# A change to a kernel

A Trainium2 kernel in Tile. Each change is traced through the code before it is run; then its result is given, and at the end why.

## The inputs

The reference program's inputs, by name, type and shape:

~~~text
L0_attn_x: float32 [2, 2048, 512]
L0_attn_Wq: float32 [512, 2048]
L0_attn_Wk: float32 [512, 2048]
L0_attn_Wv: float32 [512, 2048]
L0_attn_Wa: float32 [512, 16]
L0_attn_ba: float32 [16]
L0_attn_Wb: float32 [512, 16]
L0_attn_bb: float32 [16]
L0_attn_Wg: float32 [512, 2048]
L0_attn_Wo: float32 [2048, 512]
L0_attn_qcw: float32 [2048, 4]
L0_attn_qcb: float32 [2048]
L0_attn_kcw: float32 [2048, 4]
L0_attn_kcb: float32 [2048]
L0_attn_vcw: float32 [2048, 4]
L0_attn_vcb: float32 [2048]
L0_attn_ln_w: float32 [128]
L0_attn_ln_b: float32 [128]
L0_ffn_topk_idx: int32 [2, 256, 4]
L0_ffn_topk_weight: float32 [2, 256, 4]
L0_ffn_gate_weight: float32 [16, 352, 512]
L0_ffn_up_weight: float32 [16, 352, 512]
L0_ffn_down_weight: float32 [16, 512, 352]
~~~

## The kernel

This version passes the check below. Parts that the changes do not touch are left out, as marked.

~~~python
from contextlib import ExitStack
from functools import partial
import concourse.bass as bass
import concourse.tile as tile
from concourse import mybir
from concourse._compat import with_exitstack
F32 = mybir.dt.float32
I32 = mybir.dt.int32
AF = mybir.ActivationFunctionType
E = mybir.EngineType
ALU = mybir.AluOpType
PSUM = bass.MemoryType.PSUM
DRAM = bass.MemoryType.DRAM
P = 128
NB, T, HID = 2, 2048, 512
H, D, KS = 16, 128, 4
# ... lines 17 to 22 stand in the diff
HG = 2
NP = H // HG
NHC = HG * NC
Q = 32
NQ = C // Q
NE, FI, TOPK, NFT = 16, 352, 4, 512
FT = [(0, 128), (128, 128), (256, 96)]
FC = NFT // P
NT = NFT * TOPK // P + NE - 1
EPS = 1e-5
DW = C + 1
K_LE, K_LT, K_GT, K_ONE, K_COL = range(5)
N_CONST = 5
@with_exitstack
def block_kernel(ctx, tc, x, wq, wk, wv, wg, wo, wa, wb, ba, bb, par, consts,
                 topk_idx, topk_w, ew0, ew1, ew2, ewd0, ewd1, out):
# ... lines 39 to 50 stand in the diff
    prm = cp.tile([P, 3 * H * (KS + 1) + 2], F32)
    nc.sync.dma_start(out=prm, in_=par)
    def tap(p, h, j):
        o = (p * H + h) * KS + j
        return prm[:, o:o + 1]
    def cbias(p, h):
        o = 3 * H * KS + p * H + h
        return prm[:, o:o + 1]
# ... lines 59 to 62 left out
    second = cp.tile([P, 1], F32)
# ... lines 64 to 69 left out
    bt = {}
    tw = cp.tile([P, FC * TOPK], F32)
    pos = cp.tile([P, FC * TOPK], I32)
    wrow = cp.tile([P, NT], I32)
# ... lines 74 to 80 stand in the diff
              for p in range(NP)] for b in range(NB)]
    bt_d = dp.tile([P, NC, H], F32, name="bt_d")
    oT_d = [[dp.tile([P, H, C], F32, name=f"oT_d{b}_{c}") for c in range(NC)] for b in range(NB)]
    y_d = dp.tile([NT * P, HID], F32, name="y_d")
    xn_d = dp.tile([NFT, HID], F32, name="xn_d")
    k_d = [[dp.tile([HG, P, BLK], F32, name=f"k_d{u}_{k}") for k in range(NBK)]
           for u in range(NB * NP)]
    aT_d = [dp.tile([P, NHC, C], F32, name=f"aT_d{u}") for u in range(NB * NP)]
    X_d = [dp.tile([2, HG, NQ, NC, Q * Q], F32, name=f"X_d{u}") for u in range(NB * NP)]
# ... lines 90 to 112 stand in the diff
    def load_w(pool, tag, w, h0, name):
        t = pool.tile([P, NKT, HG * D], F32, tag=tag, name=name, bufs=1)
        nc.sync.dma_start(out=t, in_=w[:, h0 * D:(h0 + HG) * D].rearrange("(k p) f -> p k f", p=P))
        return t
    def proj_part(ps, w, h, xt, ks):
# ... lines 118 to 127 stand in the diff
    def load_wk(u):
        if u < NB * NP and u not in wks:
            wks[u] = load_w(ap, "wk", wk, u % NP * HG, f"wk{u}")
    rows = {}
    def ask(u, blk, h):
        if u < NB * NP:
            rows[u, blk, h] = row = ap.tile([P, CB * DW], F32, tag="row", name="row")
            nc.sync.dma_start(
                out=row, in_=a_d[u // NP][u % NP * HG + h, blk * CB * DW:(blk + 1) * CB * DW]
                .partition_broadcast(P))
    def dec_start(u, blk, h):
        dec = ap.tile([P, CB, DW], F32, tag="decA", name="decA", bufs=2)
        for c in range(CB):
            ci, hh = blk * CB + c, u % NP * HG + h
            nc.scalar.activation(dec[:, c, :], unit, AF.Identity, scale=bt[u // NP][:, ci, hh:hh + 1])
        return dec
    def dec_run(dec, u, blk, h):
        flat, n = dec.rearrange("p c j -> p (c j)"), CB * DW
        i = nc.vector.tensor_tensor_scan(flat, rows.pop((u, blk, h)), flat, 0.0, ALU.mult, ALU.add)
        nc.sync.dma_start(out=dec_d[u // NP][u % NP][blk][:, h * n:(h + 1) * n], in_=flat)
        m = blk * HG + h + 1
        ask(u + m // (NBK * HG), m // HG % NBK, m % HG)
        return i
    def scores(ps, kt):
        for c in range(CB):
            a = kt[:, c * C:(c + 1) * C]
            nc.tensor.matmul(ps[:, c * C:(c + 1) * C], lhsT=a, rhs=a, start=True, stop=True)
    def put_a(ps, dec, u, blk, h):
        aT = ap.tile([P, CB, C], F32, tag="aTf", name="aTf", bufs=2)
        nc.vector.scalar_tensor_tensor(
            aT, ps.rearrange("p (c j) -> p c j", c=CB), -1.0 / D, dec[:, :, 0:C], ALU.mult, ALU.mult)
        o = h * NC + blk * CB
        nc.sync.dma_start(out=aT_d[u][:, o:o + CB, :], in_=aT)
    def begin_keys(u):
        load_wk(u)
        if u == NP:
            bt[1] = beta_of()
            nc.sync.dma_start(out=bt[1], in_=bt_d)
    def inverses(u):
        Y = ap.tile([P, Q, Q], F32, tag="Y", name="Y")
# ... lines 168 to 174 left out
        for j in range(1, Q - 1):
# ... lines 176 to 178 left out
            col, row = Y[:, 0:j, j:j + 1], Y[:, j:j + 1, j + 1:]
# ... lines 180 to 187 left out
        X = ap.tile([P, Q, Q], F32, tag="X", name="X")
        nc.gpsimd.tensor_copy(X, Y.rearrange("p j i -> p i j"))
        for s, t in enumerate((X, Y)):
            nc.sync.dma_start(out=X_d[u][s].rearrange("h g c e -> (h g c) e"),
# ... lines 192 to 209 stand in the diff
    blocks = [(u, blk) for u in range(NB * NP) for blk in range(NBK)]
# ... lines 211 to 217 stand in the diff
        if u not in ws:
            ws[u] = [load_w(bp, tag, w, u % NP * HG, f"{tag}{u}") for tag, w in WS]
        decs = bp.tile([P, HG, CB, DW], F32, tag="decB", name="decB")
        nc.sync.dma_start(
            out=decs, in_=dec_d[b][u % NP][blk].rearrange("p (h c j) -> p h c j", h=HG, c=CB))
        kt = bp.tile([P, HG, BLK], F32, tag="k", name="k")
        nc.sync.dma_start(out=kt, in_=k_d[u][blk].rearrange("h p t -> p h t"))
        qt = bp.tile([P, HG, BLK], F32, tag="q", name="q")
        qg = bp.tile([P, HG, BLK], F32, tag="qg", name="qg")
        have[n] = (decs, kt, qt, qg, [None] * HG, [])
    def load_ops(n):
        u, blk = blocks[n]
        op = ops[n % 2]
        for h in range(HG):
            hc = slice(h * NC + blk * CB, h * NC + (blk + 1) * CB)
            cc = slice(blk * CB, (blk + 1) * CB)
            def put(k, row, a, q=Q):
                nc.sync.dma_start(out=op[k][row:row + q, :, row:row + q], in_=a)
            def block(form, g):
                return X_d[u][form, h, g, cc, :].rearrange("c (i j) -> i c j", j=Q)
            for pr in range(2):
                lo, hi, row = 2 * pr, 2 * pr + 1, 64 * h + Q * (1 - pr)
                put("a32", row, aT_d[u][lo * Q:hi * Q, hc, hi * Q:(hi + 1) * Q])
                put("ihi", row, block(1, hi))
                nc.sync.dma_start(out=op["ilo"][row:row + Q], in_=block(0, lo))
            for g in range(2):
                row = 64 * h + Q * g
                col = Q * (2 - g)
                nc.sync.dma_start(out=op["top"][row:row + Q, :, col:col + Q], in_=block(0, g))
                put("bot", 64 * h + Q * g, block(1, 2 + g))
            put("a64", 64 * h, aT_d[u][0:64, hc, 64:C], 64)
    def gate_tile(n):
        g = have[n][-1]
# ... lines 251 to 270 stand in the diff
            return
# ... lines 272 to 280 stand in the diff
        if p == 0:
            nc.scalar.activation(qt[:, h, :], cv, AF.Silu)
            yield
            nc.gpsimd.tensor_tensor(qg[:, h, :], qt[:, h, :], gin, ALU.mult)
        else:
            vs[h] = bp.tile([P, BLK], F32, tag="v", name="v", bufs=4)
            nc.scalar.activation(vs[h], cv, AF.Silu)
    def key_item(u, blk, h, xts, later=None):
        b = u // NP
# ... lines 290 to 303 stand in the diff
        yield
        conv_sum(raw, cv, 1, h0 + h)
        yield
        kt = ap.tile([P, BLK], F32, tag="kf", name="kf", bufs=2)
        nc.scalar.activation(kt, cv, AF.Silu)
# ... lines 309 to 321 stand in the diff
                pass
    opp = ctx.enter_context(tc.tile_pool(name="ops", bufs=1))
    ops += [{k: opp.tile([P, CB, n], F32, tag=f"{k}{i}", name=f"{k}_{i}")
             for k, n in (("a32", C), ("ilo", Q), ("ihi", C), ("top", 3 * Q), ("bot", C), ("a64", C))}
# ... lines 326 to 329 left out
    with ExitStack() as es:
        pre = es.enter_context(tc.tile_pool(name="pre", bufs=1))
        cstf = pre.tile([P, N_CONST * P + 1], F32, tag="cst", name="cst")
        wab = pre.tile([P, NKT, 2 * H], F32, tag="wab", name="wab")
        nc.sync.dma_start(out=wab[:, :, 0:H], in_=wa.rearrange("(k p) h -> p k h", p=P))
        nc.sync.dma_start(out=wab[:, :, H:], in_=wb.rearrange("(k p) h -> p k h", p=P))
        bab = pre.tile([P, 2 * H], F32, tag="bab", name="bab")
# ... lines 337 to 342 stand in the diff
        def fetch(b, g):
            for i, tag in enumerate(("q", "qg")):
                t = bp.tile([P, 2, HID], F32, tag=tag, name="xin")
                for c in range(g * CB + 2 * i, g * CB + 2 * i + 2):
                    xins[b, c] = t[:, c % 2, :]
                    nc.sync.dma_start(out=xins[b, c], in_=x[b, c * C:(c + 1) * C, :])
        def moments(b, g):
            mv = np_.tile([P, CB, 2], F32, tag="mv", name="mv")
# ... lines 351 to 356 left out
            rs = np_.tile([P, CB], F32, tag="rs", name="rs")
# ... lines 358 to 367 left out
        def turned(b, c):
            g, i = divmod(c, CB)
            if b > 0:
                if i % 2 == 0:
                    xts[b, c] = half("xt", [P, NKT, 2 * C])
                else:
                    xts[b, c] = xts[b, c - 1]
# ... lines 375 to 382 stand in the diff
            for k in range(NKT):
                nc.tensor.transpose(pt[:, k * P:(k + 1) * P], xn[:, k * P:(k + 1) * P], ident)
            nc.scalar.copy(to, pt.rearrange("p (k t) -> p k t", k=NKT))
        def gated(b, c):
            to = turns.pop((b, c))
            if c == 0:
                psgs[b] = bank(ps_o, "o")
# ... lines 390 to 399 stand in the diff
            nc.vector.tensor_tensor(
                z, psgs.pop(b).rearrange("p (c h) -> p c h", c=NC),
                bass.AP(bab.tensor, bab.offset, [bab.ap[0], (0, NC), bab.ap[1]]), ALU.add)
            nc.vector.scalar_tensor_tensor(az, z, -1.0, z, ALU.mult, ALU.max)
# ... lines 404 to 422 left out
            def rows_of(s):
                pt = bank(ps_c, "c")
# ... lines 425 to 439 left out
            for name, m in (("in", K_LE), ("ex", K_LT), ("sf", K_GT), ("to", K_ONE)):
                pc = bank(ps_c, "c")
# ... lines 442 to 457 left out
            yield
        fetch(0, 0)
        begin_keys(0)
        nc.sync.dma_start(out=cstf, in_=consts[:, DW:])
# ... lines 462 to 467 stand in the diff
                if i not in kgen:
                    kgen[i] = key_item(*keyed[i], get_xT, later if i >= 8 else None)
                next(kgen[i], None)
        def saves():
# ... lines 472 to 474 left out
        with tc.manual_schedule(engines={E.PE, E.DVE, E.Activation, E.Pool}):
            moments(0, 0)
            for g in range(NBK):
                for c in range(g * CB, (g + 1) * CB):
                    scaled(0, c)
                    turned(0, c)
                    if c > 0:
                        gated(0, c - 1)
                    if c % CB == 1 and g + 1 < NBK:
# ... lines 484 to 489 stand in the diff
                    key_step(g - 1), key_step(g - 1)
            gated(0, NC - 1)
            d0, d1 = decays(0), decays(1)
            fetch(1, 0), fetch(1, 1)
# ... lines 494 to 500 left out
            key_step(2)
            drain(d0)
            scaled(1, 0), scaled(1, 1)
# ... lines 504 to 510 stand in the diff
                old = t - 3
                if t == 11:
                    loads(0)
                    firsts = [item(0, what, h, later)
                              for what, h in (("q", 0), ("v", 0), ("q", 1), ("v", 1), ("g", 0), ("g", 1))]
                if t == 11:
                    inv = inverses(0)
                    next(inv)
                p = firsts[t - 11] if 0 <= t - 11 < 6 else iter(())
                p1 = firsts[t - 12] if 0 <= t - 12 < 6 else iter(())
                if first:
# ... lines 522 to 528 stand in the diff
                    turned(1, n1 + 1)
                else:
                    next(d1, None)
# ... lines 532 to 537 left out
                put_a(pk, dec, *keyed[old])
                key_step(t)
                next(p1, None), next(p1, None)
# ... lines 541 to 546 stand in the diff
                    if n1 < NC:
                        scaled(1, n1), scaled(1, n1 + 1)
                    if n1 % CB and nxt + 1 < NBK:
# ... lines 550 to 556 left out
            drain(d1, r, inv)
# ... lines 558 to 561 left out
        return t.rearrange("p (h j) -> p h j", h=HG)
    def wide(a):
        n = a.ap[1][1]
# ... lines 565 to 570 stand in the diff
        u, blk = blocks[n]
        b = u // NP
        hs = slice((u % NP) * HG, (u % NP) * HG + HG)
        decs, kt, qt, _, vs, _ = have[n]
        op = ops[n % 2]
        ci, cs = blk * CB + c, slice(c * C, (c + 1) * C)
        inv = invs[(n * CB + c) % len(invs)]
# ... lines 578 to 581 left out
        px = bank(ps_l, "l")
        nc.tensor.matmul(px[:, 0:Q], lhsT=op["a32"][:, c, :], rhs=op["ilo"][:, c, :],
                         start=True, stop=True)
        pk = bank(ps_l, "l")
# ... lines 586 to 589 left out
        xs = k2.tile([P, Q], F32, tag="xs", name="xs")
# ... lines 591 to 595 left out
        pz = bank(ps_l, "l")
# ... lines 597 to 607 left out
        kv = k2.tile([P, 2, HG, D], F32, tag="kv", name="kv")
# ... lines 609 to 614 left out
        nc.gpsimd.tensor_tensor(kg, kv[:, 0], bcast(gd1[b][:, ci, hs], D), ALU.mult)
        yield
        px = bank(ps_l, "l")
# ... lines 618 to 624 stand in the diff
        yield
        pz = bank(ps_l, "l")
        nc.tensor.matmul(pz[:, 0:C], lhsT=xs, rhs=bot, start=True, stop=True)
# ... lines 628 to 630 left out
    def after(n, c):
        u, blk = blocks[n]
        b = u // NP
        h0 = (u % NP) * HG
        _, kt, _, qg, _, _ = have[n]
        pT, kv, kg, inv = found.pop((n, c))
        ci, cs = blk * CB + c, slice(c * C, (c + 1) * C)
# ... lines 638 to 673 left out
        po = bank(ps_o, "o")
# ... lines 675 to 681 left out
        mv = k2.tile([P, HG, 2], F32, tag="mv", name="mv")
        for h in range(HG):
            st = k2.tile([P, 6], F32, tag="st", name="st")
            nc.vector.bn_stats(st, po[:, h * D:(h + 1) * D])
            nc.vector.bn_aggr(mv[:, h, :], st)
# ... lines 687 to 704 stand in the diff
            nc.tensor.transpose(pt[:, h * C:(h + 1) * C], o[:, h, :], ident)
        yield
        oT = k2.tile([P, HG, C], F32, tag="oT", name="oT")
# ... lines 708 to 710 left out
        nc.vector.scalar_tensor_tensor(
            oT, gate_tile(n)[:, :, cs], 1.0, oT, ALU.add, ALU.mult)
        nc.sync.dma_start(out=oT_d[b][ci][:, h0:h0 + HG, :], in_=oT)
    def recurrence(b, first):
# ... lines 715 to 739 stand in the diff
                            for _ in inv:
                                pass
# ... lines 742 to 858 stand in the diff
    idx = small("idx", n, I32)
    nc.sync.dma_start(out=idx.rearrange("p (c k) -> p c k", c=FC),
                      in_=topk_idx.rearrange("(c p) k -> p c k", p=P))
# ... lines 862 to 871 left out
    for e in range(NE):
        nc.vector.scalar_tensor_tensor(sel[:, e * n:(e + 1) * n], idf, float(e), ones, ALU.is_equal, ALU.mult)
    cum = small("cum", NE * n)
    nc.vector.tensor_tensor_scan(cum, goes, sel, 0.0, ALU.mult, ALU.add)
# ... lines 876 to 885 stand in the diff
    nc.vector.tensor_copy(cnt, pc[:, 0:NE * n].rearrange("p (e n) -> p e n", n=n)[:, :, n - 1])
    tiles = small("tiles", NE)
    nc.vector.memset(tiles, 0.0)
# ... lines 889 to 900 left out
    at = cum
# ... lines 902 to 919 left out
    first = small("first", NT + 1)
# ... lines 921 to 929 left out
    hot = small("hot", n * NT).rearrange("p (n i) -> p n i", n=n)
    nc.vector.tensor_tensor(hot, ge[:, :, 0:NT], ge[:, :, 1:], ALU.subtract)
    for c in range(FC):
# ... lines 933 to 939 stand in the diff
            place = mp.tile([P, P], F32, tag="place", name="place", bufs=8)
            nc.vector.tensor_scalar(place, cst[:, K_COL, :], nth[:, i:i + 1], None, ALU.is_equal)
            places.append(place)
# ... lines 943 to 947 left out
def experts(nc, bank, ps_p, half, mp, ident, wrow, trow, xn_d, y_d, ews, ewd):
# ... lines 949 to 953 left out
        return gather(mp.tile([P, HID], F32, tag="xg", name="xg", bufs=1), xn_d, trow, i)
# ... lines 955 to 960 left out
    xg, w = tokens(0), [gate_up(0, f) for f in range(len(FT))]
    yield
    for i in range(NT):
        pt = bank(ps_p, "p")
# ... lines 965 to 967 left out
        xt = mp.tile([P, NKT, P], F32, tag="xgT", name="xgT", bufs=1)
# ... lines 969 to 974 left out
        for f, (_, fn) in enumerate(FT):
# ... lines 976 to 992 left out
        for f, (_, fn) in enumerate(FT):
# ... lines 994 to 996 left out
        y = mp.tile([P, HID], F32, tag="xgT", name="y", bufs=1)
# ... lines 998 to 1005 left out
    row, col = i[:, None], i[None, :]
# ... lines 1007 to 1018 left out
    parts = {f"ew{i}": gu[..., f0:f0 + fn].reshape(NE * P, -1) for i, (f0, fn) in enumerate(FT)}
# ... lines 1020 to 1024 left out
def kernel(**inputs):
# ... lines 1026 to 1042 left out
    args = [nc.dram_tensor(k, v.shape, mybir.dt.from_np(v.dtype), kind="ExternalInput").ap()
            for k, v in arrays.items()]
    args.append(nc.dram_tensor("out", (NB, T, HID), F32, kind="ExternalOutput").ap())
# ... lines 1046 to 1049 left out
~~~

## The check

Each version is built for the chip and then run in the instruction-level simulator with its race detector on. The run must end, and the outputs must be finite and agree with the reference within bounds. A version can fail by a data race, a semaphore race, a deadlock, NaN or inf, wrong values, a read of memory that it has not written, or a refusal by the build. The simulator fills memory that was never written with NaN and refuses most reads of bytes that still belong to an earlier tile. Tile gives a tile its slot at its first write; tiles of one tag take their slots in the order in which the code first writes them, while other ready work may be reordered; a deadlock over slots is found when the kernel is built. The race detector takes semaphore waits and drains, with what follows from them, as order. Queue order serves between TensorE's matmuls and transposes, except in the row-tile case below; on another engine it does not order a compute instruction's write after an earlier compute instruction's read, whatever the distance. It also counts as data races, when nothing orders them, two engines on one PSUM bank and 32-partition quadrant, reads included; two matmuls from different row tiles of one tiling mode into one bank and quadrant; and two Pool instructions in which different Q7 cores both read or both write the same 16 partitions, the cores being counted from each operand's start partition. A wait on an engine's compute instruction covers its earlier compute instructions. Most reads of SBUF or PSUM bytes last written under another tensor's name are refused, padding included.

## Change 1, to the kernel above

~~~diff
--- before.py
+++ after.py
@@ -17,6 +17,7 @@
 C = 128
 NC = T // C
 BLK = 512
+TH = BLK // 2
 NBK = T // BLK
 CB = BLK // C
 NKT = HID // P
@@ -39,12 +40,18 @@
     nc = tc.nc
     cp = ctx.enter_context(tc.tile_pool(name="const", bufs=1))
     dp = ctx.enter_context(tc.tile_pool(name="spill", bufs=1, space=DRAM))
-    ps_p = ctx.enter_context(tc.tile_pool(name="ps_p", bufs=3, space=PSUM))
+    ps_p = ctx.enter_context(tc.tile_pool(name="ps_p", bufs=1, space=PSUM))
+    ps_y = ctx.enter_context(tc.tile_pool(name="ps_y", bufs=1, space=PSUM))
+    ps_z = ctx.enter_context(tc.tile_pool(name="ps_z", bufs=1, space=PSUM))
     ps_l = ctx.enter_context(tc.tile_pool(name="ps_l", bufs=2, space=PSUM))
     ps_c = ctx.enter_context(tc.tile_pool(name="ps_c", bufs=2, space=PSUM))
     ps_o = ctx.enter_context(tc.tile_pool(name="ps_o", bufs=1, space=PSUM))
     def bank(pool, tag):
         return pool.tile([P, 512], F32, tag=tag, name=tag)
+    turn = [0]
+    def any_bank():
+        turn[0] += 1
+        return bank(*((ps_p, "p"), (ps_y, "y"), (ps_z, "z"))[turn[0] % 3])
     unit = cp.tile([P, DW], F32)
     nc.sync.dma_start(out=unit, in_=consts[:, 0:DW])
     ident = unit[:, 1:DW]
@@ -74,7 +81,7 @@
     trow = cp.tile([P, NT], I32)
     halo = [[cp.tile([P, KS - 1], F32, tag=f"halo{p}{h}", name=f"halo{p}{h}") for h in range(HG)]
             for p in range(3)]
-    xT_d = dp.tile([NBK, P, NKT * BLK], F32, name="xT_d")
+    xs_d = [[dp.tile([P, 7, 2 * TH], F32, name=f"xs_d{b}_{k}") for k in range(NBK)] for b in range(NB)]
     a_d = [dp.tile([H, NC * DW], F32, name=f"a_d{b}") for b in range(NB)]
     gin_d = [dp.tile([H, T], F32, name=f"gin_d{b}") for b in range(NB)]
     dec_d = [[[dp.tile([P, CB * HG * DW], F32, name=f"dec_d{b}_{p}_{k}") for k in range(NBK)]
@@ -90,23 +97,31 @@
     xp = ctx.enter_context(tc.tile_pool(name="xT", bufs=1))
     ap = ctx.enter_context(tc.tile_pool(name="first", bufs=1))
     cvp = ctx.enter_context(tc.tile_pool(name="conv", bufs=3))
+    x0 = {}
     xT = {}
-    def conv_taps(ps, p, h0, h, blk, later=None):
+    def new_raw(p, h, blk):
         raw = cvp.tile([P, KS - 1 + BLK], F32, tag="raw", name="raw")
         if blk == 0:
             nc.gpsimd.memset(raw[:, 0:KS - 1], 0.0)
         else:
             nc.gpsimd.tensor_copy(raw[:, 0:KS - 1], halo[p][h])
+        return raw
+    def save_halo(raw, p, h, blk):
+        if blk < NBK - 1:
+            nc.gpsimd.tensor_copy(halo[p][h], raw[:, BLK:])
+    def last_tap(of, p, h0, h):
+        cv = cvp.tile([P, BLK], F32, tag="cv", name="cv")
+        nc.scalar.activation(cv, of, AF.Identity, bias=cbias(p, h0 + h), scale=tap(p, h0 + h, KS - 1))
+        return cv
+    def conv_taps(ps, p, h0, h, blk, later=None):
+        raw = new_raw(p, h, blk)
         nc.scalar.copy(raw[:, KS - 1:], ps)
-        if blk < NBK - 1:
-            save = partial(nc.gpsimd.tensor_copy, halo[p][h], raw[:, BLK:])
-            if later is None:
-                save()
-            else:
-                later.append(save)
-        cv = cvp.tile([P, BLK], F32, tag="cv", name="cv")
-        nc.scalar.activation(cv, ps, AF.Identity, bias=cbias(p, h0 + h), scale=tap(p, h0 + h, KS - 1))
-        return raw, cv
+        save = partial(save_halo, raw, p, h, blk)
+        if later is None:
+            save()
+        else:
+            later.append(save)
+        return raw, last_tap(ps, p, h0, h)
     def conv_sum(raw, cv, p, h):
         for j in range(KS - 2, -1, -1):
             nc.vector.scalar_tensor_tensor(cv, raw[:, j:j + BLK], tap(p, h, j), cv, ALU.mult, ALU.add)
@@ -118,10 +133,6 @@
         for k in ks:
             nc.tensor.matmul(ps, lhsT=w[:, k, h * D:(h + 1) * D], rhs=xt[k],
                              start=(k == 0), stop=(k == NKT - 1))
-    def proj(w, h, xt):
-        ps = bank(ps_p, "p")
-        proj_part(ps, w, h, xt, range(NKT))
-        return ps
     wks = {}
     def beta_of():
         return ap.tile([P, NC, H], F32, tag="bt", name="bt")
@@ -192,18 +203,7 @@
                               in_=t.rearrange("p i j -> p (i j)"))
         yield
     def get_xT(b, blk):
-        if (b, blk) not in xT:
-            xT[b, blk] = xp.tile([P, NKT, BLK], F32, tag="xT", name=f"xT{b}_{blk}", bufs=NBK)
-            nc.sync.dma_start(out=xT[b, blk], in_=xT_d[blk].rearrange("p (k t) -> p k t", k=NKT))
-        return [xT[b, blk][:, k, :] for k in range(NKT)]
-    def ahead(b, blk):
-        xa = []
-        for i in range(2):
-            t = half("xA", [P, 2, BLK])
-            nc.sync.dma_start(out=t, in_=xT_d[blk][:, i * 2 * BLK:(i + 1) * 2 * BLK]
-                              .rearrange("p (k t) -> p k t", k=2))
-            xa += [t[:, 0, :], t[:, 1, :]]
-        return xa
+        return [x0[blk][:, k, :] for k in range(NKT)]
     def half(name, shape):
         return xp.tile(shape, F32, tag="xA", name=name, bufs=3)
     bp = ctx.enter_context(tc.tile_pool(name="blk", bufs=2, reuse_waits="tile"))
@@ -211,7 +211,7 @@
     WS = (("wq", wq), ("wv", wv), ("wg", wg))
     ws, have, found, state, outs = {}, {}, {}, {}, {}
     ops = []
-    PLAN = (("q", 0), ("k", 0)), (("q", 1), ("v", 0)), (("g", 0), ("k", 1)), (("v", 1), ("g", 1))
+    PLAN = "qvkg"
     def loads(n):
         u, blk = blocks[n]
         b = u // NP
@@ -251,20 +251,21 @@
         if not g:
             g.append(bp.tile([P, HG, BLK], F32, tag="g", name="g"))
         return g[0]
+    def get_gin(b, head, blk):
+        gin = bp.tile([P, BLK], F32, tag="gin", name="gin", bufs=1)
+        nc.sync.dma_start(out=gin, in_=gin_d[b][head, blk * BLK:(blk + 1) * BLK].partition_broadcast(P))
+        return gin
     def item(n, what, h, later=None):
         u, blk = blocks[n]
         b = u // NP
         h0 = (u % NP) * HG
         _, _, qt, qg, vs, _ = have[n]
-        ps = bank(ps_p, "p")
+        ps = any_bank()
         i = "qvg".index(what)
         xt, w = get_xT(b, blk), ws[u][i]
         proj_part(ps, w, h, xt, range(2))
         yield
         proj_part(ps, w, h, xt, range(2, NKT))
-        if (blk, h) == (NBK - 1, HG - 1) and (u + 1) // NP == b:
-            tag, w = WS[i]
-            ws.setdefault(u + 1, [None] * 3)[i] = load_w(bp, tag, w, (u + 1) % NP * HG, f"{tag}{u + 1}")
         yield
         if what == "g":
             nc.scalar.activation(gate_tile(n)[:, h, :], ps, AF.Tanh, scale=0.5)
@@ -272,9 +273,7 @@
         p = 0 if what == "q" else 2
         raw, cv = conv_taps(ps, p, h0, h, blk, later)
         if p == 0:
-            gin = bp.tile([P, BLK], F32, tag="gin", name="gin", bufs=1)
-            nc.sync.dma_start(
-                out=gin, in_=gin_d[b][h0 + h, blk * BLK:(blk + 1) * BLK].partition_broadcast(P))
+            gin = get_gin(b, h0 + h, blk)
         yield
         conv_sum(raw, cv, p, h0 + h)
         yield
@@ -290,14 +289,14 @@
         h0 = u % NP * HG
         if (blk, h) == (0, 0):
             begin_keys(u)
-        ps = bank(ps_p, "p")
+        ps = any_bank()
         if h == 0:
             xas[u] = xts(b, blk)
         xt, w = xas[u], wks[u]
         proj_part(ps, w, h, xt, range(2))
         yield
         proj_part(ps, w, h, xt, range(2, NKT))
-        if (blk, h) == (NBK - 1, HG - 1) and u + 1 != NP + 2:
+        if (blk, h) == (NBK - 1, HG - 1):
             load_wk(u + 1)
         yield
         raw, cv = conv_taps(ps, 1, h0, h, blk, later)
@@ -309,13 +308,6 @@
         nc.sync.dma_start(out=k_d[u][blk][h], in_=kt)
         kts[u, blk, h] = kt
     kts, xas = {}, {}
-    def projection(n):
-        loads(n)
-        for what, h in (("q", 0), ("v", 0), ("q", 1), ("v", 1), ("g", 0), ("g", 1)):
-            for _ in item(n, what, h):
-                pass
-            yield
-        load_ops(n)
     def drain(*gens):
         for g in gens:
             for _ in g:
@@ -337,6 +329,7 @@
         nc.sync.dma_start(out=bab[:, 0:H], in_=ba.partition_broadcast(P))
         nc.sync.dma_start(out=bab[:, H:], in_=bb.partition_broadcast(P))
         cst = cstf[:, 0:N_CONST * P].rearrange("p (n j) -> p n j", j=P)
+        xp0 = es.enter_context(tc.tile_pool(name="x0", bufs=NBK))
         np_ = es.enter_context(tc.tile_pool(name="norm", bufs=2))
         mp = es.enter_context(tc.tile_pool(name="moe", bufs=2))
         xins, xns, xts, turns, psgs = {}, {}, {}, {}, {}
@@ -375,8 +368,8 @@
                 to = xts[b, c][:, :, c % 2 * C:(c % 2 + 1) * C]
             else:
                 if i == 0:
-                    xT[b, g] = xp.tile([P, NKT, BLK], F32, tag="xT", name=f"xT{b}_{g}", bufs=NBK)
-                to = xT[b, g][:, :, i * C:(i + 1) * C]
+                    x0[g] = xp0.tile([P, NKT, BLK], F32, tag="x0", name=f"x0_{g}")
+                to = x0[g][:, :, i * C:(i + 1) * C]
             turns[b, c] = to
             xn = xns.pop((b, c))
             pt = bank(ps_c, "c")
@@ -390,10 +383,23 @@
             for k in range(NKT):
                 nc.tensor.matmul(psgs[b][:, c * 2 * H:(c + 1) * 2 * H], lhsT=to[:, k, :],
                                  rhs=wab[:, k, :], start=(k == 0), stop=(k == NKT - 1))
-            if b > 0 and c % 2 == 1:
-                g, o = c // CB, (c - 1) % CB * C
-                nc.sync.dma_start(
-                    out=xT_d[g].rearrange("p (k t) -> p k t", k=NKT)[:, :, o:o + 2 * C], in_=xts[b, c])
+        def combine(b, g):
+            if b > 0:
+                first, second = xts[b, g * CB], xts[b, g * CB + 2]
+            else:
+                first, second = x0[g][:, :, 0:TH], x0[g][:, :, TH:]
+            b11, b21, b12, b22 = first[:, 0:2], first[:, 2:], second[:, 0:2], second[:, 2:]
+            eng = nc.vector if b > 0 else nc.gpsimd
+            def new():
+                return bp.tile([P, 2, TH], F32, tag="v", name="t", bufs=4)
+            t1, t2, t4 = new(), new(), new()
+            eng.tensor_tensor(t1, b12, b11, ALU.subtract)
+            eng.tensor_tensor(t2, b22, t1, ALU.subtract)
+            eng.tensor_tensor(t4, b21, t2, ALU.subtract)
+            t3 = b12 if b > 0 else new()
+            eng.tensor_tensor(t3, b22, b12, ALU.subtract)
+            for i, t in enumerate((b11, b21, t2, t1, t3, t4, b22)):
+                nc.sync.dma_start(out=xs_d[b][g][:, i, :].rearrange("p (k t) -> p k t", k=2), in_=t)
         def decays(b):
             four = [bp.tile([P, 2, 2 * NC * H], F32, tag="g", name=n) for n in ("zaz", "lgtwo")]
             z, az, lg, _ = (t[:, i, :].rearrange("p (c h) -> p c h", c=NC) for t in four for i in range(2))
@@ -462,6 +468,7 @@
         fetch(0, 1)
         later = []
         keyed = [(u, blk, h) for u in range(2) for blk in range(NBK) for h in range(HG)]
+        keyed += [(2, 0, h) for h in range(HG)]
         kgen, pend, decs0 = {}, {}, {}
         def key_step(i):
             if 0 <= i < len(keyed):
@@ -484,6 +491,7 @@
                         moments(0, g + 1)
                 if g + 2 < NBK:
                     fetch(0, g + 2)
+                combine(0, g)
                 if g > 1:
                     key_step(g - 2)
                 if 0 < g < 3:
@@ -504,7 +512,7 @@
             key_step(1), key_step(0)
             moments(1, 1)
             n1 = 0
-            r = route(nc, bank, ps_p, mp, cst, cstf[:, N_CONST * P:], topk_idx, topk_w, tw, pos, wrow, trow)
+            r = route(nc, any_bank, mp, cst, cstf[:, N_CONST * P:], topk_idx, topk_w, tw, pos, wrow, trow)
             inv, firsts = iter(()), []
             for t in range(3, len(keyed) + 3):
                 first = t < 11
@@ -522,7 +530,7 @@
                     turned(1, n1)
                 dec = dec_start(*keyed[old])
                 key_step(t - 2)
-                pk = bank(*((ps_l, "l") if old < 8 else (ps_p, "p")))
+                pk = bank(ps_l, "l") if old < 8 else any_bank()
                 scores(pk, kts.pop(keyed[old]))
                 if first:
                     gated(1, n1)
@@ -541,6 +549,8 @@
                 next(p, None)
                 if first:
                     n1 += 2
+                    if n1 % CB == 0:
+                        combine(1, n1 // CB - 1)
                     nxt = n1 // CB + 1
                     if n1 % CB and 1 < nxt < NBK:
                         moments(1, nxt)
@@ -565,6 +575,133 @@
         return bass.AP(a.tensor, a.offset, [a.ap[0], (0, C // n), a.ap[1]])
     HW = HG * D
     k2 = ctx.enter_context(tc.tile_pool(name="chunk", bufs=2, reuse_waits="tile"))
+    sums, parts, owed = {}, {}, []
+    def summed(tag, u, w):
+        s = k2.tile([P, 3, 2, D], F32, tag=f"s{tag}", name=f"s{tag}{u}", bufs=1)
+        sums[tag, u] = s
+        a11, a12, a21, a22 = w[:, 0:2, 0:D], w[:, 2:, 0:D], w[:, 0:2, D:], w[:, 2:, D:]
+        nc.gpsimd.tensor_tensor(s[:, 0], a21, a22, ALU.add)
+        yield
+        nc.gpsimd.tensor_tensor(s[:, 1], s[:, 0], a11, ALU.subtract)
+        yield
+        nc.gpsimd.tensor_tensor(s[:, 2], a12, s[:, 1], ALU.subtract)
+        yield
+        nc.gpsimd.tensor_tensor(a21, a11, a21, ALU.subtract)
+    PARTS = ((0, 2), (2, 4), (4, 5), (5, 7))
+    def x_part(j, b, blk, where=None):
+        lo, hi = PARTS[j]
+        t = half("xa", [P, 2, 2, TH]) if where is not None else k2.tile(
+            [P, 2, 2, TH], F32, tag="xr", name="xr", bufs=4)
+        (parts if where is None else where)[j] = t
+        nc.sync.dma_start(out=t[:, 0:hi - lo], in_=xs_d[b][blk][:, lo:hi, :].rearrange(
+            "p s (k t) -> p s k t", k=2))
+    def x_of(n):
+        return blocks[n][0] // NP, blocks[n][1]
+    def group(what, u, blk, xs, n=None, used=None):
+        b, h0 = u // NP, u % NP * HG
+        if what == "k":
+            if blk == 0:
+                begin_keys(u)
+            p, w, s = 1, wks[u], sums["wk", u]
+        else:
+            i = "qvg".index(what)
+            p, w, s = (0, 2, None)[i], ws[u][i], sums[WS[i][0], u]
+        a = (w[:, 0:2, 0:D], w[:, 2:, 0:D], s[:, 2], w[:, 2:, D:], s[:, 0], s[:, 1], w[:, 0:2, D:])
+        def product(ps, i, j, slot, start):
+            for k in range(2):
+                nc.tensor.matmul(ps[:, 0:TH], lhsT=a[i - 1][:, k, :], rhs=xs[j][:, slot, k, :],
+                                 start=start and k == 0, stop=k == 1, skip_group_check=not start)
+        def snap(i):
+            e = k2.tile([P, TH], F32, tag=f"e{i}", name=f"e{i}", bufs=1)
+            nc.scalar.copy(e, py[:, 0:TH])
+            return e
+        def raw_of(h):
+            if p is None:
+                return cvp.tile([P, KS - 1 + BLK], F32, tag="raw", name="raw")
+            return new_raw(p, h, blk)
+        lo, hi = slice(KS - 1, KS - 1 + TH), slice(KS - 1 + TH, KS - 1 + BLK)
+        py, pz = bank(ps_y, "y"), bank(ps_z, "z")
+        product(py, 1, 0, 0, True)
+        product(pz, 2, 0, 1, True)
+        if used:
+            used(0)
+        yield
+        e = snap(1)
+        r0 = raw_of(0)
+        nc.vector.tensor_tensor(r0[:, lo], pz[:, 0:TH], e, ALU.add)
+        yield
+        pz = bank(ps_z, "z")
+        product(py, 6, 1, 0, False)
+        product(pz, 5, 1, 1, True)
+        if used:
+            used(1)
+        yield
+        e2 = snap(2)
+        yield
+        product(py, 7, 2, 0, False)
+        if used:
+            used(2)
+        yield
+        e3 = snap(3)
+        r1 = raw_of(1)
+        nc.vector.tensor_tensor(r1[:, hi], pz[:, 0:TH], e3, ALU.add)
+        yield
+        product(py, 4, 3, 0, False)
+        product(pz, 3, 3, 1, False)
+        if used:
+            used(3)
+        if blk == NBK - 1:
+            if what == "k":
+                load_wk(u + 1)
+                if u + 1 < NB * NP:
+                    owed.append(summed("wk", u + 1, wks[u + 1]))
+            elif (u + 1) // NP == b:
+                tag, w = WS[i]
+                ws.setdefault(u + 1, [None] * 3)[i] = w = load_w(bp, tag, w, (u + 1) % NP * HG, f"{tag}{u + 1}")
+                owed.append(summed(tag, u + 1, w))
+        yield
+        if what == "g":
+            g = gate_tile(n)
+            nc.scalar.activation(g[:, 1, 0:TH], py[:, 0:TH], AF.Tanh, scale=0.5)
+            nc.vector.tensor_tensor(r0[:, hi], pz[:, 0:TH], e2, ALU.add)
+            yield
+            nc.scalar.activation(g[:, 0, :], r0[:, KS - 1:], AF.Tanh, scale=0.5)
+            nc.scalar.activation(g[:, 1, TH:], r1[:, hi], AF.Tanh, scale=0.5)
+            return
+        nc.scalar.copy(r1[:, lo], py[:, 0:TH])
+        nc.vector.tensor_tensor(r0[:, hi], pz[:, 0:TH], e2, ALU.add)
+        yield
+        for h, r in enumerate((r0, r1)):
+            cv = last_tap(r[:, KS - 1:], p, h0, h)
+            save_halo(r, p, h, blk)
+            if what == "q":
+                gin = get_gin(b, h0 + h, blk)
+            yield
+            conv_sum(r, cv, p, h0 + h)
+            yield
+            if what == "q":
+                _, _, qt, qg, _, _ = have[n]
+                nc.scalar.activation(qt[:, h, :], cv, AF.Silu)
+                nc.gpsimd.tensor_tensor(qg[:, h, :], qt[:, h, :], gin, ALU.mult)
+            elif what == "v":
+                vs = have[n][4]
+                vs[h] = bp.tile([P, BLK], F32, tag="v", name="v", bufs=4)
+                nc.scalar.activation(vs[h], cv, AF.Silu)
+            else:
+                kt = ap.tile([P, BLK], F32, tag="kf", name="kf", bufs=2)
+                nc.scalar.activation(kt, cv, AF.Silu)
+                nc.sync.dma_start(out=k_d[u][blk][h], in_=kt)
+                kts[u, blk, h] = kt
+            yield
+    def projection(n):
+        loads(n)
+        u, blk = blocks[n]
+        for what, (tag, _), w in zip("qvg", WS, ws[u]):
+            drain(summed(tag, u, w))
+            used = (lambda j: x_part(j, *x_of(n + 1))) if what == "g" else None
+            for _ in group(what, u, blk, parts, n, used):
+                yield
+        load_ops(n)
     ex = experts(nc, bank, ps_p, half, k2, ident, wrow, trow, xn_d, y_d, (ew0, ew1, ew2), (ewd0, ewd1))
     next(ex)
     def before(n, c):
@@ -618,7 +755,7 @@
         nc.tensor.matmul(px[:, 0:C], lhsT=op["a64"][:, c, :], rhs=wide(top[:, 0:64]), start=True, stop=True)
         yield
         xs = k2.tile([P, C], F32, tag="xs2", name="xs2")
-        nc.vector.tensor_copy(xs, px[:, 0:C])
+        nc.scalar.copy(xs, px[:, 0:C])
         for h in range(HG):
             r = slice(64 * h, 64 * h + 64)
             nc.scalar.copy(inv[64:C, h, 64:C], bot[r, r])
@@ -687,18 +824,21 @@
         rs = k2.tile([P, HG], F32, tag="rs", name="rs")
         nc.vector.tensor_scalar(rs, mv[:, :, 1], EPS, None, ALU.add)
         nc.gpsimd.tensor_tensor(rs, rs, mhalf[:, 0:HG], ALU.pow)
-        outs[n, c] = (po, mv, rs)
+        nb = k2.tile([P, HG], F32, tag="nb", name="nb")
+        for h in range(HG):
+            nc.gpsimd.tensor_scalar(nb[:, h:h + 1], mv[:, h, 0:1], rs[:, h:h + 1], -1.0, ALU.mult, ALU.mult)
+        outs[n, c] = (po, nb, rs)
     def output(n, c):
         u, blk = blocks[n]
         b = u // NP
         h0, ci, cs = (u % NP) * HG, blk * CB + c, slice(c * C, (c + 1) * C)
-        po, mv, rs = outs.pop((n, c))
+        po, nb, rs = outs.pop((n, c))
         for _ in range(3):
             yield
         o = k2.tile([P, HG, D], F32, tag="o", name="o")
         for h in range(HG):
-            nc.vector.tensor_scalar(o[:, h, :], po[:, h * D:(h + 1) * D], mv[:, h, 0:1],
-                                    rs[:, h:h + 1], ALU.subtract, ALU.mult)
+            nc.scalar.activation(o[:, h, :], po[:, h * D:(h + 1) * D], AF.Identity,
+                                 bias=nb[:, h:h + 1], scale=rs[:, h:h + 1])
         yield
         pt = bank(ps_c, "c")
         for h in range(HG):
@@ -715,25 +855,33 @@
         for _ in first:
             pass
         n0 = b * NP * NBK
-        steps = [(n, c) for n in range(n0, n0 + NP * NBK) for c in range(CB)]
+        n1 = n0 + NP * NBK
+        steps = [(n, c) for n in range(n0, n1) for c in range(CB)]
         none = iter(())
-        slots = []
         wos = None
+        ahead = {}
         def step(g):
             next(g, None)
-        inv = last = hold = none
-        mine = {}
+        inv = last = tail = older = none
+        pending = []
         with tc.manual_schedule(engines={E.PE, E.DVE, E.Activation, E.Pool}):
+            if b == 0:
+                for j in range(len(PARTS)):
+                    x_part(j, *x_of(n0 + 1))
+                drain(summed("wq", 0, ws[0][0]))
+                owed.extend(((summed("wv", 0, ws[0][1])), summed("wk", 2, wks[2]), summed("wg", 0, ws[0][2])))
+            due = [(0, g) for g in owed]
+            owed.clear()
             for m, at in enumerate([*steps, None, None]):
                 z = after(*steps[m - 1]) if 0 < m <= len(steps) else none
                 y = output(*steps[m - 2]) if m > 1 else none
-                a, pair, key = none, [none, none], None
+                a, grp, key, sm = none, none, None, none
+                c = m % CB
                 if at:
                     n, c = at
                     u, blk = blocks[n]
-                    ci = blk * CB + c
                     if c == 0:
-                        if n + 1 < n0 + NP * NBK:
+                        if n + 1 < n1:
                             loads(n + 1)
                             load_ops(n + 1)
                         if blk == 0:
@@ -742,117 +890,142 @@
                             inv = inverses(u + 1) if u + 1 < NB * NP else none
                             step(inv)
                     a = before(n, c)
-                    for i, (what, h) in enumerate(PLAN[c]):
-                        if what == "k":
-                            if u + 2 < NB * NP:
-                                key = (u + 2, blk, h)
-                                pair[i] = key_item(*key, get_xT if (u + 2) // NP == b else ahead)
-                        elif n + 1 < n0 + NP * NBK:
-                            pair[i] = item(n + 1, what, h)
-                A, B = pair
-                ps = None
+                    what = PLAN[c]
+                    ku, kb = (u + 2, blk + 1) if blk < NBK - 1 else (u + 3, 0)
+                    if c == 1 and ku < NB * NP and ku // NP != b and n + 1 < n1:
+                        ahead.clear()
+                        for j in range(3):
+                            x_part(j, ku // NP, kb, ahead)
+                    if what == "k":
+                        if ku < NB * NP:
+                            if (ku // NP, kb) == x_of(n + 1):
+                                grp = group("k", ku, kb, parts)
+                            else:
+                                grp = group("k", ku, kb, ahead,
+                                            used=lambda j: j == 0 and x_part(3, ku // NP, kb, ahead))
+                            pending += [(ku, kb, h) for h in range(HG)]
+                    elif n + 1 < n1:
+                        more = what == "g" and n + 2 < NB * NP * NBK and (n + 2 < n1 or b == 0)
+                        grp = group(what, *blocks[n + 1], parts, n + 1,
+                                    (lambda j: x_part(j, *x_of(n + 2))) if more else None)
+                if due and due[0][0] <= m:
+                    sm = due.pop(0)[1]
                 if m >= len(steps) - NC and b == NB - 1:
                     ci = m - len(steps) + NC
                     if ci == 1:
-                        wos = load_wo(b)
+                        wos = load_wo((xp, "xA", 2, 3), (xp, "xA", 2, 3), (xp, "xA", 2, 3), (ap, "wk", 2, 1), (ap, "Y", 2, 1),
+                                      (ap, "X", 2, 1), (ap, "kf", 1, 2), (ap, "kf", 1, 2), (ap, "decA", 1, 2), (ap, "decA", 1, 2))
                     if ci == 3:
-                        slots.append(pieces())
-                    if ci == 4:
-                        slots.append([(big(), H)])
+                        slot = Slot((ap, "row", 4, 1), (k2, "xg", 4, 1), (k2, "xgT", 4, 1), (k2, "swk", 4, 1))
+                        slot.ask(b, 0)
                     for _ in last:
                         pass
-                    last = none
-                    if ci > 3:
-                        last = out_chunk(b, ci - 4, wos, *got)
-                    if ci >= 3:
-                        got = get_out(b, ci - 3, slots[(ci - 3) % 2])
-                step(z), step(a), step(hold), step(last)
-                step(A), step(z), step(a), step(hold)
-                if at and ci > 0:
+                    last = out_chunk(b, ci - 4, wos, slot, ci - 3) if ci > 3 else none
+                if c < HG and pending and m > 0:
+                    key = pending.pop(0)
+                step(tail), step(older), step(z), step(a), step(last), step(tail)
+                step(grp), step(a), step(z), step(tail), step(y), step(y), step(y), step(y), step(sm)
+                if key:
+                    dec = dec_start(*key)
+                if at and (blk, c) != (0, 0):
                     step(inv)
-                step(z), step(a), step(ex), step(last)
-                step(A), step(z), step(a), step(y), step(y), step(y), step(y), step(hold), step(ex)
-                step(z), step(a), step(y), step(A), step(last)
-                if at and ci > 0:
+                step(z), step(a), step(grp), step(ex), step(last)
+                step(grp), step(z), step(tail), step(a), step(ex), step(sm)
+                if key:
+                    dec_run(dec, *key)
+                step(a), step(z), step(y), step(grp), step(last)
+                if key:
+                    ps = bank(ps_p, "p")
+                    scores(ps, kts.pop(key))
+                if at and (blk, c) != (0, 0):
                     step(inv)
-                step(B), step(a), step(z), step(y), step(A)
-                step(a), step(ex), step(last), step(y)
-                done = mine.pop("kt", None)
-                if done:
-                    ps = bank(ps_p, "p")
-                    scores(ps, kts.pop(done[0]))
+                step(grp), step(a), step(z), step(tail), step(y), step(sm)
                 if key:
-                    mine["dec"] = dec_start(*key)
-                step(B), step(a), step(A), step(y)
-                if done:
-                    put_a(ps, done[1], *done[0])
-                if key:
-                    dec = mine.pop("dec")
-                    dec_run(dec, *key)
-                    mine["kt"] = (key, dec)
-                step(ex)
-                if at and ci > 0:
+                    put_a(ps, dec, *key)
+                step(a), step(grp), step(ex), step(last), step(y)
+                step(grp), step(a), step(y), step(tail), step(ex), step(sm)
+                if at and (blk, c) != (0, 0):
                     step(inv)
-                for g in (a, z, y, hold, A):
+                for g in (a, z, y):
                     for _ in g:
                         pass
-                hold = B
-        for g in (hold, last):
+                for _ in older:
+                    pass
+                older, tail = tail, grp
+                for _ in sm:
+                    pass
+                due += [(m + 2, g) for g in owed]
+                owed.clear()
+        for g in (older, tail, last):
             for _ in g:
                 pass
-        if slots:
+        drain(*(g for _, g in due))
+        if wos:
             for c in range(NC - 2, NC):
-                if c > NC - 2:
-                    got = get_out(b, c, slots[c % 2])
-                drain(out_chunk(b, c, wos, *got))
-    def big():
-        return xp.tile([P, H, C], F32, tag="xT", name="oTf", bufs=NBK)
-    def load_wo(b):
+                drain(out_chunk(b, c, wos, slot, c + 1))
+    def load_wo(*places):
         wos = []
-        for pool, tag, n, bufs in ((xp, "xA", 2, 3), (xp, "xA", 2, 3), (ap, "wk", 2, 1), (ap, "Y", 2, 1), (ap, "X", 2, 1),
-                                   (ap, "kf", 1, 2), (ap, "kf", 1, 2), (xp, "xT", 4, NBK)):
-            t = pool.tile([P, n, HID], F32, tag=tag, name=f"wo{b}_{len(wos)}", bufs=bufs)
+        for pool, tag, n, bufs in places:
+            t = pool.tile([P, n, HID], F32, tag=tag, name=f"wo{len(wos)}", bufs=bufs)
             o = len(wos) * D
             nc.sync.dma_start(out=t, in_=wo[o:o + n * D, :].rearrange("(h p) o -> p h o", p=P))
             wos += [t[:, h, :] for h in range(n)]
         return wos
-    def pieces():
-        return [(half("oTa", [P, 8, C]), 8),
-                *((ap.tile([P, 4, C], F32, tag="decA", name="oTa", bufs=2), 4) for _ in range(2))]
-    def get_out(b, c, parts):
-        heads = []
-        for t, n in parts:
-            o = len(heads)
+    class Slot:
+        def __init__(self, *places):
+            self.places, self.tiles = places, [None] * len(places)
+        def part(self, i, b, c):
+            pool, tag, n, bufs = self.places[i]
+            o = sum(p[2] for p in self.places[:i])
+            self.tiles[i] = t = pool.tile([P, n, C], F32, tag=tag, name="oTp", bufs=bufs)
             nc.sync.dma_start(out=t, in_=oT_d[b][c][:, o:o + n, :])
-            heads += [t[:, h, :] for h in range(n)]
-        xin = ap.tile([P, HID], F32, tag="aTf", name="xf", bufs=2)
-        nc.sync.dma_start(out=xin, in_=x[b, c * C:(c + 1) * C, :])
-        return heads, xin
-    def out_chunk(b, c, wos, heads, xin):
+        def ask(self, b, c):
+            for i in range(len(self.places)):
+                self.part(i, b, c)
+            self.get_x(b, c)
+        def get_x(self, b, c):
+            self.xin = ap.tile([P, HID], F32, tag="aTf", name="xf", bufs=2)
+            nc.sync.dma_start(out=self.xin, in_=x[b, c * C:(c + 1) * C, :])
+    def out_chunk(b, c, wos, slot, then=NC, pool=None):
+        xin = slot.xin
+        if then < NC:
+            slot.get_x(b, then)
         if b == 0 and c < FC:
             for j in range(c * TOPK, (c + 1) * TOPK):
                 yk = bp.tile([P, HID], F32, tag="v", name="yk", bufs=4)
                 nc.gpsimd.indirect_dma_start(
                     yk, None, y_d, bass.IndirectOffsetOnAxis(ap=pos[:, j:j + 1], axis=0))
                 nc.vector.scalar_tensor_tensor(xin, yk, tw[:, j:j + 1], xin, ALU.mult, ALU.add)
-        py = bank(ps_p, "p")
-        for h in range(H):
-            nc.tensor.matmul(py, lhsT=heads[h], rhs=wos[h], start=(h == 0), stop=(h == H - 1))
-            if h % 4 == 3:
-                if h == H - 1:
+        py = bank(*(pool or (ps_p, "p")))
+        h = 0
+        for i, t in enumerate(list(slot.tiles)):
+            n = slot.places[i][2]
+            for k in range(n):
+                nc.tensor.matmul(py, lhsT=t[:, k, :], rhs=wos[h], start=(h == 0), stop=(h == H - 1))
+                h += 1
+                if k == n - 1 and then < NC:
+                    slot.part(i, b, then)
+                if h == H:
                     nc.vector.tensor_tensor(xin, py, xin, ALU.add)
                     nc.sync.dma_start(out=out[b, c * C:(c + 1) * C, :], in_=xin)
-                yield
+                if h % 4 == 0:
+                    yield
     recurrence(0, ())
-    slots = [[(big(), H)] for _ in range(NBK - 1)]
-    wos, first = load_wo(0), projection(NP * NBK)
+    slots = [Slot((bp, "k", 8, 2), (bp, "g", 8, 2)),
+             Slot((bp, "decB", 8, 2), (ap, "decA", 4, 2), (ap, "decA", 4, 2)),
+             Slot((k2, "kv", 4, 2), (k2, "kv", 4, 2), (k2, "xg", 4, 1), (k2, "xgT", 4, 1))]
+    wos = load_wo((xp, "xA", 2, 3), (xp, "xA", 2, 3), (xp, "xA", 2, 3), (ap, "Y", 2, 1), (ap, "X", 2, 1),
+                  (ap, "kf", 1, 2), (ap, "kf", 1, 2), (bp, "q", 2, 2), (bp, "qg", 2, 2))
+    first = projection(NP * NBK)
+    for s in range(3):
+        slots[s].ask(0, s)
     for c in range(NC):
-        drain(out_chunk(0, c, wos, *get_out(0, c, slots[c % 3 if c < 12 else 1 + c % 2])))
-        if c > 12:
-            next(first, None)
-            next(first, None)
+        drain(out_chunk(0, c, wos, slots[c % 3], c + 3, (ps_l, "l")))
+        if c > 9:
+            for _ in range(8):
+                next(first, None)
     recurrence(1, first)
-def route(nc, bank, ps, mp, cst, number, topk_idx, topk_w, tw, pos, wrow, trow):
+def route(nc, any_bank, mp, cst, number, topk_idx, topk_w, tw, pos, wrow, trow):
     n = FC * TOPK
     def small(tag, cols, dt=F32):
         return mp.tile([P, cols], dt, tag=tag, name=tag, bufs=1)
@@ -876,10 +1049,10 @@
     run = goes
     nc.vector.tensor_tensor(run, cum, sel, ALU.subtract)
     yield
-    pr = bank(ps, "p")
+    pr = any_bank()
     nc.tensor.matmul(pr[:, 0:NE * n], lhsT=cst[:, K_LT, :], rhs=sel, start=True, stop=False)
     nc.tensor.matmul(pr[:, 0:NE * n], lhsT=cst[:, K_ONE, :], rhs=run, start=False, stop=True)
-    pc = bank(ps, "p")
+    pc = any_bank()
     nc.tensor.matmul(pc[:, 0:NE * n], lhsT=cst[:, K_ONE, :], rhs=cum, start=True, stop=True)
     yield
     cnt = small("cnt", NE)
@@ -933,7 +1106,7 @@
         h = hot[:, c * TOPK:(c + 1) * TOPK, :]
         nc.vector.tensor_scalar(h, h, tokf[:, c:c + 1], None, ALU.mult)
     yield
-    pt = bank(ps, "p")
+    pt = any_bank()
     for i0 in range(0, n, 8):
         places = []
         for i in range(i0, i0 + 8):
~~~

### Trace

1. The diff, hunk by hunk.
- `TH = 256`.
- `ps_p` goes from 3 banks to 1; `ps_y` and `ps_z` get 1 each; `any_bank` rotates over the three.
- `xT_d` is replaced by `xs_d[b][k]`, [128, 7, 512].
- `conv_taps` is split into `new_raw`, `save_halo` and `last_tap`. `proj`, `ahead` and tag `xT` go; `x0` (4 bufs) lives in the `pre` scope.
- `combine` writes `xs_d`, using up to four tiles of tag `v`.
- `keyed` grows by (2,0,0) and (2,0,1).
- New in `k2`: `summed` (tags `swq`, `swv`, `swg`, `swk`), `x_part` (`xr`, 4 bufs), `group` (`e1` to `e3`) and `nb`.
- One copy and the output normalisation move to ScalarE. `recurrence` is re-stepped; `Slot`, `load_wo` and `out_chunk` are rebuilt; `route` takes `any_bank`.

2. Is the seven-product algebra right? `summed` gives s0=a21+a22, s1=s0-a11, s2=a12-s1, and a21 becomes a11-a21. `combine` gives t1=b12-b11, t2=b22-t1, t4=b21-t2, t3=b22-b12.
- `py` runs P1, +P6, +P7, +P4. `pz` is P2, then in a new bank P5, +P3.
- r0[lo]=P2+P1=C11. r1[hi]=P5+(P1+P6+P7)=C22. r1[lo]=P1+P6+P7+P4=C21; t4 has the opposite sign to the usual form, so the plus is right. r0[hi]=P5+P3+e2=C12.
- DRAM order (b11,b21,t2,t1,t3,t4,b22) with PARTS (0,2),(2,4),(4,5),(5,7) gives each product its operand. Part 2 loads one slot and only slot 0 is read.

3. Do the `has_written` bits support this? The first product of each bank has `start=start and k == 0`; later ones do not. By the Trainium skill's PSUM page, a matmul without `first_mm` adds where the bit is set, and the hardware allows synchronised mid-group reads. `py` and `pz` have separate pools, so no other start clears them. A [128,256] output covers only columns already started. Closed.

4. Are `py` and `pz` free before the next group? A main pass has seven `step(grp)`, and the seventh yield follows P4 and P3. The next pass begins with `step(tail)`, which emits the `py` copy (or Tanh) and the `pz` add before the next `step(grp)`. The second `pz` comes at resume 3, after the read at resume 2. No slot cycle.

5. Tag `raw` has 3 bufs: tail r0 in 0, tail r1 in 1, new r0 in 2, new r1 back in 0. New r1 is at resume 6; tail r0 finished `conv_sum` at tail resume 3. The next r0 reuses r1's slot, finished at tail resume 6. For `g`, head columns are never written, and the reads start at KS-1; r1[lo] is not read either. No unwritten bytes.

6. Key timing: group (2,1) runs at m=2, six tail steps at m=3 end with `conv_sum` for h=1, and `older` emits the last Silu at m=4. `scores` takes h=0 at m=4 and h=1 at m=5. For b=0, n=31, c=2 gives (10,0), scored at m=128 and 129, both in the loop. `begin_keys(8)` is at m=94, after the u=7 keys at m=92 and 93, so `bt[0]` can be released.

7. Are changed weights read unchanged anywhere? `summed` overwrites `a21` in `ws[0]` and `wks[2]`. Items of block 0 and keys (2,0,h) are emitted before `recurrence(0)`, so the write follows them as a tracked dependency. Due order: wv at m=0 for the group at m=1, wk at 1 for 2, wg at 2 for 3. Later, q loads at m and is due at m+2, used at m+4; k is loaded at 122, due at 124, used at 126 for u=10.

8. Who fills `parts`? At the start x_of(1); each `g` group refills part j after its products. n=30 loads block 32, which serves both the key group at n=31 and `projection(32)`. That projection loads block 33. Lambdas are called within the same m, so late binding of `n`, `ku`, `kb` is harmless.

9. `ahead` takes three `xA` tiles, first at m=93, and the fourth reuses part 0 after its products. `experts` also uses `half`. It has had 372 resumes in the loop by then, and 4 per step remain. Its yield count stands in omitted lines, so this cannot be decided here.

10. `ps_p` with one bank is shared by `experts` and `scores`. Two expert steps precede `scores` and two follow `put_a`, which suits a bank taken and emptied in pairs. Whether the expert code ever holds a bank across `scores`, or two at once, is in omitted lines. It remains a risk. `out_chunk` in b=1 holds `p` through a step, but the last key is long finished.

11. `combine(1, g)` writes t3 over b12. All other uses of b12 precede it, and b12 is not stored. For b=0 a fresh t3 leaves `x0` intact for the later `gated(0, c)`. The batch-1 form keeps two `xA` tiles of three. The transfer out precedes reuse.

12. `Slot`: 8+8, 8+4+4 and 4·4 heads are 16 each; b=1 has 4·4. `load_wo` totals 16 in both calls. Largest shapes hold: 1032 for `decB`, 516 for `row`, 768 for `swk`. Three `xf` tiles meet two `aTf` slots: xf2 waits for chunk 0's store, which needs only xf0. SP is outside the manual order, so the store can be scheduled first. At c=10 `loads(32)` takes the `k` slot of chunk 9 and `decB` of chunk 10; its `q` and `qg` tiles, first written later, go to the slots not held by `wos`. In b=1, chunk 15's output is emitted at ci=17, before the final drains ask for it.

13. Space after `pre`: `xT` frees 4·8192=32768 bytes. Added: 4·3072 + 4·4096 + 3·1024 = 31744, plus two small `nb` slots, 64 at 32-byte padding: 31808. It fits by difference. PSUM: 1+1+1+2+2+1=8 banks.

14. `output` reads `po` on ScalarE with [P,1] bias and scale, the affine form the Trainium skill's ScalarE page gives; nb=-mean·rs is correct. `nb` is made on Pool from SBUF only. The read is at the fourth `step(y)`, with `after` only two steps in; the omitted body hides its `po` write, but this read now comes earlier relative to it than before.

15. The printed lines show no fault. The riskiest new access is `experts` and `scores` on the single `ps_p` bank; the stepping in pairs around `scores` is the line that should close it. The forecast is a pass, with a slot deadlock as the main alternative.

Verdict before the run: it passes the check (chance of passing: 73 in 100).

### Result

The version passed the check. It also gave the right result on a Trainium2 chip.

## Why change 1 passed

A near version produced NaN or inf:

~~~text
NonfiniteError: X_d1_298 has 4096 nan elements, 100%
~~~

From that version to this one:

~~~diff
--- before.py
+++ after.py
@@ -928,5 +928,5 @@
                 if key:
                     dec = dec_start(*key)
-                if at and c > 0:
+                if at and (blk, c) != (0, 0):
                     step(inv)
                 step(z), step(a), step(grp), step(ex), step(last)
@@ -938,5 +938,5 @@
                     ps = bank(ps_p, "p")
                     scores(ps, kts.pop(key))
-                if at and c > 0:
+                if at and (blk, c) != (0, 0):
                     step(inv)
                 step(grp), step(a), step(z), step(tail), step(y), step(sm)
@@ -945,5 +945,5 @@
                 step(a), step(grp), step(ex), step(last), step(y)
                 step(grp), step(a), step(y), step(tail), step(ex), step(sm)
-                if at and c > 0:
+                if at and (blk, c) != (0, 0):
                     step(inv)
                 for g in (a, z, y):
~~~

The place most easily broken is `inverses(u + 1)`, which is resumed only inside the rewritten pass. It is started once at `(blk, c) == (0, 0)`. The first reader of its result is `load_ops(n + 1)` at block 3, `c == 0`, where `n + 1` is block 0 of the next unit. The drain `for _ in inv: pass` comes only one block later, so it cannot help.

By that reader, this version has given 1 + 11 × 3 = 34 resumes, through the three `if at and (blk, c) != (0, 0): step(inv)`. The near version tested `c > 0`, giving 1 + 9 × 3 = 28. The generator loops `for j in range(1, Q - 1)`, 30 trips, and writes `X_d` after them. Its inner yields are omitted, so one per trip is likely rather than printed.

The message fits. `X_d1` belongs to unit 1, and one `block(form, g)` read covers 4 chunks × 1024 = 4096 elements, all NaN: it was emitted before any write, so no dependency could order it. That is the code's emission order, and the NaN fill is the check's rule.

The kernel before the change used `ci > 0` with `ci = blk * CB + c`, the same condition and the same three places. The rewrite drops that `ci`, and the new condition preserves the count.

The trace in hindsight. The forecast was right, by incomplete reasons: no step counted `step(inv)`, the place the near version broke. Steps 2 to 8 and 13 carried the pass and recount correctly, among them seven `step(grp)`, six `step(tail)` and 31744 bytes in step 13. Step 15 named "`experts` and `scores` on the single `ps_p` bank" as riskiest; the evidence shown points instead at the resumes before `load_ops`. Steps 9, 10 and 14 rested on left-out bodies of `experts` and `after`. The result settles them for this version: no deadlock over `xA` or `ps_p`, and no conflict on the `po` read. The chip run gave the right result too.

To carry over. When a hand-stepped schedule is rewritten, count for each generator the resumes that come before the first emitted reader of what it writes to DRAM, and compare that with the yields that stand ahead of that write; a later drain does not cover an earlier reader.
